# A change to a kernel

A Trainium2 kernel in raw Bass. Each change is traced through the code before it is run; then its result is given, and at the end why.

## The inputs

From the reference program:

~~~python
kernel_name = 'mk_adj_preln_d4_adj_r2_ff6ac5'
~~~

The reference program's inputs, by name, type and shape:

~~~text
x: float32 [8, 1024, 128]
adj: int32 [1024, 1024]
L0_gnn_Wq: float32 [128, 128]
L0_gnn_bq: float32 [128]
L0_gnn_Wk: float32 [128, 128]
L0_gnn_bk: float32 [128]
L0_gnn_Wv: float32 [128, 128]
L0_gnn_bv: float32 [128]
L0_gnn_Wo: float32 [128, 128]
L0_gnn_bo: float32 [128]
L0_gnn_gamma: float32 [128]
L0_gnn_beta: float32 [128]
L1_gnn_W: float32 [128, 128]
L1_gnn_a: float32 [256, 1]
L2_gnn_W: float32 [128, 128]
L2_gnn_a: float32 [256, 1]
L3_gnn_mlp1_w: float32 [128, 256]
L3_gnn_mlp1_b: float32 [256]
L3_gnn_mlp2_w: float32 [256, 128]
L3_gnn_mlp2_b: float32 [128]
L3_gnn_W_fc: float32 [256, 256]
L3_gnn_a_fc: float32 [512, 1]
L3_gnn_W_hand: float32 [128, 128]
L3_gnn_a_hand: float32 [256, 1]
~~~

## The kernel

This version passes the check below. Parts that the changes do not touch are left out, as marked.

~~~python
import math
from contextlib import ExitStack
import concourse.bass as bass
from concourse import mybir
F32 = mybir.dt.float32
F32R = mybir.dt.float32r
BF16 = mybir.dt.bfloat16
I32 = mybir.dt.int32
ALU = mybir.AluOpType
ACT = mybir.ActivationFunctionType
AX_X = mybir.AxisListType.X
P = 128
# ... lines 13 to 16 left out
def nth(b, per, k):
    return b * per + k
# ... lines 19 to 27 left out
    def wait_apart(self, eng, sem, value):
        eng.wait_ge(sem, value)
        eng.sem_inc(self.passed, 1)
# ... lines 31 to 37 left out
def pipelined(eng, batches, step, lead):
    looped = batches - lead
    assert looped % 2 == 0 and looped >= 2
    with eng.Fori(0, looped // 2) as pair:
        for s in (0, 1):
            step(pair * 2 + s, s, pair, lead)
    for b in range(looped, batches):
        step(b, b % 2, b // 2, batches - 1 - b)
def masks_phase(nc, adj, clip_high, edge_bias, ident, NT, N):
    with ExitStack() as ctx:
        ph = Phase(nc, ctx, "high" if clip_high is not None else "bias")
# ... lines 49 to 99 left out
class Norm:
    def __init__(self, ph, NT, F, buffers=2):
        self.ph, self.NT, self.F = ph, NT, F
# ... lines 103 to 117 left out
        self.y_made = ph.sem("ln_y_made")
    def vector(self, dve, b, s, turn):
        self.statistics(dve, b, s, turn)
        self.scale(dve, b, s)
    def statistics(self, dve, b, s, turn):
        NT = self.NT
        dve.wait_ge(self.x_here[s], nth(turn, 16, 16))
        for t in range(NT):
            dve.bn_stats(self.stats[:, t, :], self.x[:, s, t, :]).then_inc(self.stats_made, 1)
        self.ph.wait_apart(dve, self.stats_made, nth(b, NT, NT))
        for t in range(NT):
            dve.bn_aggr(self.mv[:, t, :], self.stats[:, t, :]).then_inc(self.mv_made, 1)
        dve.wait_ge(self.mv_made, nth(b, NT, NT))
        dve.tensor_scalar(self.var_eps[:], self.mv[:, :, 1], LN_EPS, None, ALU.add).then_inc(self.eps_added, 1)
    def scale(self, dve, b, s):
        NT = self.NT
        dve.wait_ge(self.rstd_made, nth(b, 1, 1))
        for t in range(NT):
            dve.tensor_scalar(self.y[:, t, :], self.x[:, s, t, :], self.mv[:, t, 0:1], self.rstd[:, t:t + 1],
                              ALU.subtract, ALU.mult).then_inc(self.y_made, 1)
# ... lines 138 to 144 left out
    def gpsimd(self, pool, b):
        pool.wait_ge(self.eps_added, nth(b, 1, 1))
        pool.tensor_tensor(self.rstd[:], self.var_eps[:], self.minus_half[:], ALU.pow).then_inc(self.rstd_made, 1)
def gat_phase(nc, tag, B, N, F, edge_bias, ident, W, a, x_in, x_out, kind, resid=None, hT_in=None):
    NT = N // P
    HB = NT // 2
# ... lines 151 to 153 left out
    with ExitStack() as ctx:
        ph = Phase(nc, ctx, tag)
# ... lines 156 to 160 left out
        ln = Norm(ph, NT, F, buffers=1)
# ... lines 162 to 182 left out
        v = ph.sb("v", [P, 2, HB, F])
        vneg = ph.sb("vneg", [P, 2, HB, F])
        vexp = ph.sb("vexp", [P, 2, HB, F])
        res = ph.sb("res", [P, 2, HB, F])
# ... lines 187 to 190 left out
        acc = ph.ps("acc", [P, 2, HB, F])
# ... lines 192 to 209 left out
        prT_made = ph.sem("prT_made")
        weighed = ph.sem("weighed")
        rden_made = ph.sem("rden_made")
        v_made = ph.sem("v_made")
# ... lines 214 to 221 left out
        JOBS = 5 if normed else 4
# ... lines 223 to 228 left out
        def _(sp):
# ... lines 230 to 232 left out
            def load(b, s):
                sp.dma_start(x[:, s, :, :], rows(x_in, b)).then_inc(x_here[s], 16)
                if not normed:
                    sp.dma_start(rs[:, s, :, :], rows(resid, b)).then_inc(rs_here[s], 16)
            def load_input(b):
                first = isinstance(b, int) and b == 0
                if normed:
                    if not first:
                        ph.wait_apart(sp, ln.y_made, nth(b, NT, 0))
                    sp.dma_start(ln.x[:, 0, :, :], rows(x_in, b)).then_inc(ln.x_here[0], 16)
                else:
                    if not first:
                        ph.wait_apart(sp, work_full, nth(b, JOBS, 0))
                    sp.dma_start(hT[:], hT_in[b]).then_inc(hT_here, 16)
            load_input(0)
            load(0, 0)
            load_input(1)
            load(1, 1)
            load_input(2)
            def step(b, s, pair, left):
                for k in range(2):
                    ph.wait_apart(sp, res_made, nth(b, 2, k + 1))
                    sp.dma_start(rows(x_out, b)[:, k * HB:(k + 1) * HB, :], res[:, k, :, :]).then_inc(stored[k], 16)
                    if k == 0 and left >= 3:
                        load_input(b + 3)
                if left >= 2:
                    load(b + 2, s)
            pipelined(sp, B, step, 4)
            for k in range(2):
                sp.wait_ge(stored[k], 16 * B + 16)
        @block.gpsimd
        def _(pool):
            pool.sem_inc(weighed, 2)
            pool.sem_inc(prT_made, 2)
            pool.sem_inc(v_made, NT)
# ... lines 268 to 272 left out
            if normed:
# ... lines 274 to 276 left out
                def step(b, s, pair, left):
                    if left >= 2:
                        ln.gpsimd(pool, b + 2)
                pipelined(pool, B, step, 2)
        @block.vector
        def _(dve):
# ... lines 283 to 320 left out
            def divide(b, s, k):
                if k == 0:
                    dve.wait_ge(pr_made, nth(b, NT, NT))
                    dve.reciprocal(rden[:], den[:, s, :]).then_inc(rden_made, 1)
                    dve.wait_ge(rden_made, nth(b, 1, 1) + 1)
                dve.wait_ge(weighed, nth(b, NT, (k + 1) * HB) + 2)
                dve.wait_ge(stored[k], nth(b, 16, 16))
                for q in range(HB):
                    t = k * HB + q
                    dve.tensor_scalar(v[:, k, q, :], acc[:, k, q, :], rden[:, t:t + 1], None,
                                      ALU.mult).then_inc(v_made, 1)
                dve.wait_ge(v_made, nth(b, NT, (k + 1) * HB) + NT)
                if kind != "plain":
                    dve.tensor_scalar(vneg[:, k, :, :], v[:, k, :, :], 0.0, None, ALU.min).then_inc(vneg_made, 1)
            def post(b, s, half, k):
                xs = x[:, s, k * HB:(k + 1) * HB, :]
                if k == 0:
                    dve.wait_ge(x_here[s], nth(half, 16, 16))
# ... lines 339 to 349 left out
                if k == 0:
                    dve.wait_ge(rs_here[s], nth(half, 16, 16))
                dve.scalar_tensor_tensor(out=vneg[:, k, :, :], in0=v[:, k, :, :], scalar=-1.0,
                                         in1=rs[:, s, k * HB:(k + 1) * HB, :], op0=ALU.add,
# ... lines 354 to 357 left out
            def norm(b):
                if not isinstance(b, int) or b > 0:
                    dve.wait_ge(work_full, nth(b, JOBS, 1 - JOBS))
                ln.scale(dve, b, 0)
            if normed:
                ln.statistics(dve, 0, 0, 0)
                norm(0)
                ln.statistics(dve, 1, 0, 1)
                norm(1)
# ... lines 367 to 373 left out
            def step(b, s, pair, left):
                if left >= 2 and normed:
                    ln.statistics(dve, b + 2, 0, b + 2)
                if left >= 1:
                    for t in range(1, 3):
                        t_tile(b + 1, t)
                if left >= 2 and normed:
                    norm(b + 2)
                if left >= 1:
                    for t in range(3, NT):
                        t_tile(b + 1, t)
                divide(b, s, 0)
                if left >= 2:
                    maxima(b + 2, 0, 3)
                post(b, s, pair, 0)
                if left >= 2:
# ... lines 390 to 392 left out
                divide(b, s, 1)
                post(b, s, pair, 1)
            pipelined(dve, B, step, 2)
        @block.scalar
        def _(act):
            whole = work[:].rearrange("p a n -> p (a n)")
            def take_hT(b):
                if normed:
                    act.wait_ge(work_full, nth(b, JOBS, 1))
                    act.activation(hT[:], whole, ACT.Relu).then_inc(hT_made, 1)
            def take_s2(b):
                act.wait_ge(work_full, nth(b, JOBS, JOBS - 3))
# ... lines 405 to 407 left out
                act.activation(s2row4[:], whole, ACT.Copy, scale=4.0).then_inc(s2_made, 1)
            def take_H(b, s):
                for i, (t0, n) in enumerate(H_JOBS):
                    act.wait_ge(work_full, nth(b, JOBS, JOBS - 2 + i))
                    act.activation(H[:, s, t0:t0 + n, :],
                                   work[:, i % 2, 0:n * FE].rearrange("p (t f) -> p t f", t=n),
                                   ACT.Copy).then_inc(H_made, 1)
            def exps(b, s, t):
# ... lines 416 to 422 left out
                act.activation(pr[:, t, :], t_buf[:, t % TB, :], ACT.Exp, bias=shift[:, t:t + 1], scale=SLOPE,
                               accum_out=den[:, s, t:t + 1]).then_inc(pr_made, 1)
            def evac(b, t):
                act.wait_ge(turn_done, nth(b, NT, t + 1))
                act.wait_ge(weighed, nth(b, NT, t + 1))
                act.activation(prT[:, t % 2, :, :].rearrange("p a n -> p (a n)"), turned[:, t % 2, :],
                               ACT.Copy).then_inc(prT_made, 1)
# ... lines 430 to 441 left out
            take_hT(0)
            take_s2(0)
            take_H(0, 0)
            for t in range(NT):
                exps(0, 0, t)
            take_hT(1)
            take_s2(1)
            take_H(1, 1)
            evac(0, 0)
            evac(0, 1)
            def step(b, s, pair, left):
                for what in ORDER.split():
# ... lines 454 to 456 left out
                    elif what[0] == "n" and left >= 1:
# ... lines 458 to 460 left out
                    elif what[0] == "x" and left >= 1:
                        exps(b + 1, 1 - s, n)
                    elif what == "h" and left >= 2:
                        take_hT(b + 2)
                    elif what == "s" and left >= 2:
                        take_s2(b + 2)
                    elif what == "H" and left >= 2:
                        take_H(b + 2, s)
            pipelined(act, B, step, 2)
        @block.tensor
        def _(pe):
# ... lines 472 to 476 left out
            def turn_y(b):
                if normed:
                    pe.wait_ge(ln.y_made, nth(b, NT, NT))
# ... lines 480 to 505 left out
            def turn(b, t):
                pe.wait_ge(pr_made, nth(b, NT, t + 1))
                pe.wait_ge(prT_made, nth(b, NT, t + 1))
# ... lines 509 to 511 left out
            def weigh(b, s, t):
                k, q = t // HB, t % HB
                pe.wait_ge(prT_made, nth(b, NT, t + 1) + 2)
                if q == 0:
                    pe.wait_ge(v_made, nth(b, NT, (k + 1) * HB))
                for j in range(NT):
                    last = pe.matmul(acc[:, k, q, :], prT[:, t % 2, j, :], H[:, s, j, 0:F], start=(j == 0),
                                     stop=(j == NT - 1))
                last.then_inc(weighed, 1)
# ... lines 521 to 524 left out
            def step(b, s, pair, left):
                turn(b, 0)
                for t in range(NT):
                    if t + 1 < NT:
                        turn(b, t + 1)
                    if left >= 2 and t == 3:
                        turn_y(b + 2)
                    if left >= 2 and t == 4:
                        s2_product(b + 2)
                    weigh(b, s, t)
                if left >= 2:
                    H_products(b + 2)
            pipelined(pe, B, step, 2)
def fc_phase(nc, tag, B, N, F, ident, mlp1_w, mlp1_b, W, a, mlp2_w, mlp2_b, x_in, hT_out, h_out):
    NT = N // P
    HB = NT // 2
    W2 = 2 * F
    with ExitStack() as ctx:
        ph = Phase(nc, ctx, tag)
        ln = Norm(ph, NT, F)
        w1 = ph.sb("w1", [P, W2])
        b1 = ph.sb("b1", [P, 2])
        w_in = ph.sb("w_in", [P, 2, W2])
        wT = ph.sb("wT", [P, 2, W2])
        a_in = ph.sb("a_in", [P, 2, 2])
        wx = ph.sb("wx", [P, 2, W2 + 1])
        wa1 = ph.sb("wa1", [P, 2, 1])
        wa1_wide = ph.sb("wa1_wide", [P, 2, P])
        w2 = ph.sb("w2", [P, 2, F])
        b2 = ph.sb("b2", [P, 1])
        minus1 = ph.sb("minus1", [P, 1])
        hT = ph.sb("hT", [P, N])
        o1T = ph.sb("o1T", [P, 2, 2, N])
        H = ph.sb("H", [P, 2, NT, W2 + 2])
        f2max = ph.sb("f2max", [P, 1])
        G = ph.sb("G", [P, 1])
        mG8 = ph.sb("mG8", [P, 1])
        mG2 = ph.sb("mG2", [P, 1])
        E = ph.sb("E", [P, NT])
        D = ph.sb("D", [P, NT])
        F_raw = ph.sb("F_raw", [P, N])
        F_row = ph.sb("F_row", [P, N])
        prT = ph.sb("prT", [P, 2, NT, N])
        rden = ph.sb("rden", [P, NT])
        v = ph.sb("v", [P, 2, HB, W2])
        vexp = ph.sb("vexp", [P, 2, HB, W2])
        g = ph.sb("g", [P, 2, HB, W2])
        g2T = ph.sb("g2T", [P, 2, N])
        o2T = ph.sb("o2T", [P, 2, 512])
        o2 = ph.sb("o2", [P, 2, HB, F])
        work = ph.ps("work", [P, 2, 512])
        acc = ph.ps("acc", [P, 2, 512])
        gT_ps = ph.ps("gT_ps", [P, 2, 512])
        m2_ps = ph.ps("m2_ps", [P, 512])
        nat_ps = ph.ps("nat_ps", [P, HB, F])
        w_here = ph.sem("w_here")
        w_turned = ph.sem("w_turned")
        wT_made = ph.sem("wT_made")
        wa_done = ph.sem("wa_done")
        wa_copied = ph.sem("wa_copied")
        wext_made = ph.sem("wext_made")
        ones_made = ph.sem("ones_made")
        work_full = ph.sem("work_full")
        hT_made = ph.sem("hT_made")
        o1_made = ph.sem("o1_made")
        H_made = ph.sem("H_made")
        f2max_made = ph.sem("f2max_made")
        G_made = ph.sem("G_made")
        mG_made = ph.sem("mG_made")
        ED_made = ph.sem("ED_made")
        F_made = ph.sem("F_made")
        F_cut = ph.sem("F_cut")
        prT_made = ph.sem("prT_made")
        acc_done = ph.sem("acc_done")
        rden_made = ph.sem("rden_made")
        v_made = ph.sem("v_made")
        vneg_made = ph.sem("vneg_made")
        exp1_made = ph.sem("exp1_made")
        exp2_made = ph.sem("exp2_made")
        g_made = ph.sem("g_made")
        gT_done = ph.sem("gT_done")
        g2T_made = ph.sem("g2T_made")
        m2_done = ph.sem("m2_done")
        o2T_made = ph.sem("o2T_made")
        nat_done = ph.sem("nat_done")
        o2_made = ph.sem("o2_made")
        o2T_stored = [ph.sem("o2T_stored0"), ph.sem("o2T_stored1")]
# ... lines 612 to 617 stand in the diff
        def _(sp):
            def load(b, s):
                sp.dma_start(ln.x[:, s, :, :], rows(x_in, b)).then_inc(ln.x_here[s], 16)
            load(0, 0)
            sp.dma_start(w_in[:], W.rearrange("(c p) n -> p c n", p=P)).then_inc(w_here, 16)
            for k in range(2):
                for c in range(2):
                    sp.dma_start(a_in[:, c, k:k + 1], a[k * W2 + c * P:k * W2 + (c + 1) * P, :]).then_inc(w_here, 16)
            sp.dma_start(w1[:], mlp1_w).then_inc(w_here, 16)
            for c in range(2):
                sp.dma_start(b1[:, c:c + 1], mlp1_b[c * P:(c + 1) * P].rearrange("(p o) -> p o", o=1)).then_inc(w_here, 16)
# ... lines 629 to 644 stand in the diff
        @block.gpsimd
        def _(pool):
            for s_, n in ((g2T_made, 2), (v_made, 2), (gT_done, 2), (m2_done, 2), (o2T_made, 1), (nat_done, 2),
                          (o2_made, 1), (o2T_stored[0], 16), (o2T_stored[1], 16), (o2_stored[0], 16),
                          (o2_stored[1], 16)):
                pool.sem_inc(s_, n)
            pool.memset(minus1[:], -1.0).then_inc(ones_made, 1)
            for s_ in range(2):
                pool.memset(H[:, s_, :, W2 + 1:W2 + 2], 1.0).then_inc(ones_made, 1)
            ln.gpsimd_consts(pool)
            def reduce_G(b):
                ph.wait_apart(pool, f2max_made, nth(b, 1, 1))
                pool.partition_all_reduce(G[:], f2max[:], P, bass.bass_isa.ReduceOp.max).then_inc(G_made, 1)
            ln.gpsimd(pool, 0)
# ... lines 659 to 668 stand in the diff
            dve.wait_ge(w_here, 16 * 10)
            dve.wait_ge(w_turned, 1)
            dve.tensor_copy(wT[:].rearrange("p c (e m) -> p c e m", e=2),
                            work[:, 0, :].rearrange("p (c e m) -> p c e m", c=2, e=2)).then_inc(wT_made, 1)
            dve.tensor_copy(wx[:, :, 1:W2 + 1], w_in[:]).then_inc(wext_made, 1)
            dve.wait_ge(wa_done, 1)
            for c in range(2):
                dve.tensor_copy(wa1[:, c, :], work[:, 1, 2 * c:2 * c + 1]).then_inc(wa_copied, 1)
                dve.tensor_copy(wx[:, c, 0:1], work[:, 1, 2 * c + 1:2 * c + 2]).then_inc(wext_made, 1)
# ... lines 678 to 687 stand in the diff
                    dve.wait_ge(G_made, nth(b, 1, 0))
                dve.tensor_reduce(f2max[:], H[:, s, :, 0], AX_X, ALU.max).then_inc(f2max_made, 1)
            def minus_G(b):
                dve.wait_ge(G_made, nth(b, 1, 1))
                if not isinstance(b, int) or b > 0:
                    dve.wait_ge(F_made, nth(b, 1, 0))
                dve.tensor_scalar(mG8[:], G[:], -(1.0 - SLOPE), None, ALU.mult).then_inc(mG_made, 1)
                dve.tensor_scalar(mG2[:], G[:], -SLOPE, None, ALU.mult).then_inc(mG_made, 1)
            def cut_F(b):
                dve.wait_ge(F_made, nth(b, 1, 1))
                if not isinstance(b, int) or b > 0:
                    dve.wait_ge(prT_made, nth(b, NT, 0))
                dve.tensor_scalar(F_row[:], F_raw[:], 1.0, None, ALU.min).then_inc(F_cut, 1)
                dve.wait_ge(F_cut, nth(b, 1, 1))
                dve.wait_ge(ED_made, nth(b, 2, 2))
            def probs(b, s, j0, j1):
                for j in range(j0, j1):
                    dve.tensor_scalar(prT[:, s, j, :], F_row[:], E[:, j:j + 1], D[:, j:j + 1], ALU.max,
                                      ALU.mult).then_inc(prT_made, 1)
            def divide(b, t):
                dve.wait_ge(acc_done, nth(b, NT, t + 1))
                dve.reciprocal(rden[:, t:t + 1], acc[:, t % 2, W2:W2 + 1]).then_inc(rden_made, 1)
                dve.wait_ge(rden_made, nth(b, NT, t + 1))
                dve.tensor_scalar(v[:, t // HB, t % HB, :], acc[:, t % 2, 0:W2], rden[:, t:t + 1], None,
                                  ALU.mult).then_inc(v_made, 1)
            def negative(b, k):
                dve.wait_ge(v_made, nth(b, NT, (k + 1) * HB) + 2)
                dve.tensor_scalar(vexp[:, k, :, :], v[:, k, :, :], 0.0, None, ALU.min).then_inc(vneg_made, 1)
            def positive(b, k):
                dve.wait_ge(exp2_made, nth(b, 2, k + 1))
                dve.wait_ge(gT_done, nth(b, 2, k + 1))
                dve.scalar_tensor_tensor(out=g[:, k, :, :], in0=v[:, k, :, :], scalar=0.0, in1=vexp[:, k, :, :],
                                         op0=ALU.max, op1=ALU.add).then_inc(g_made, 1)
            def add_o1(b, s, k):
                dve.wait_ge(gT_done, nth(b, 2, k + 1) + 2)
                dve.wait_ge(m2_done, nth(b, 2, k + 1))
# ... lines 724 to 760 stand in the diff
            two = lambda ap: ap.rearrange("p a n -> p (a n)")
            def take_hT(b):
                act.wait_ge(work_full, nth(b, JOBS, 1))
                act.activation(hT[:], two(work[:]), ACT.Relu).then_inc(hT_made, 1)
            def take_o1(b, s, c):
                act.wait_ge(work_full, nth(b, JOBS, 2 + c))
                if c == 0 and (not isinstance(b, int) or b > 0):
                    act.wait_ge(g2T_made, nth(b, 2, 0))
                act.activation(o1T[:, s, c, :], two(work[:]), ACT.Relu, bias=b1[:, c:c + 1]).then_inc(o1_made, 1)
            def take_H(b, s, i):
                act.wait_ge(work_full, nth(b, JOBS, 4 + i))
                act.activation(H[:, s, 2 * i:2 * i + 2, 0:W2 + 1], work[:, :, 0:W2 + 1], ACT.Copy).then_inc(H_made, 1)
            def exp_f2(b, s):
                act.wait_ge(mG_made, nth(b, 2, 2))
                if not isinstance(b, int) or b > 0:
                    act.wait_ge(prT_made, nth(b, NT, 0))
                act.activation(E[:], H[:, s, :, 0], ACT.Exp, bias=mG8[:], scale=1.0 - SLOPE).then_inc(ED_made, 1)
                act.activation(D[:], H[:, s, :, 0], ACT.Exp, bias=mG2[:], scale=SLOPE).then_inc(ED_made, 1)
            def exp_f1(b):
                act.wait_ge(work_full, nth(b, JOBS, 8))
                if not isinstance(b, int) or b > 0:
                    act.wait_ge(F_cut, nth(b, 1, 0))
                act.activation(F_raw[:], two(work[:]), ACT.Exp, bias=mG8[:], scale=-(1.0 - SLOPE)).then_inc(F_made, 1)
            def elu_exps(b, k):
                act.wait_ge(vneg_made, nth(b, 2, k + 1))
                act.activation(vexp[:, k, :, :], vexp[:, k, :, :], ACT.Exp).then_inc(exp1_made, 1)
                act.wait_ge(exp1_made, nth(b, 2, k + 1))
                act.activation(vexp[:, k, :, :], vexp[:, k, :, :], ACT.Exp, bias=minus1[:]).then_inc(exp2_made, 1)
            def take_o2T(b, k):
                act.wait_ge(m2_done, nth(b, 2, k + 1) + 2)
                act.wait_ge(o2T_stored[k], nth(b, 16, 16))
                act.wait_ge(nat_done, nth(b, 2, k + 1))
                act.activation(o2T[:, k, :], m2_ps[:], ACT.Relu, bias=b2[:]).then_inc(o2T_made, 1)
            def take_o2(b, k):
                act.wait_ge(nat_done, nth(b, 2, k + 1) + 2)
                act.wait_ge(o2_stored[k], nth(b, 16, 16))
                act.activation(o2[:, k, :, :], nat_ps[:], ACT.Copy).then_inc(o2_made, 1)
            act.wait_ge(w_here, 16 * 10)
            act.wait_ge(ones_made, 3)
            take_hT(0)
            take_o1(0, 0, 0)
            take_o1(0, 0, 1)
            for i in range(4):
# ... lines 804 to 829 stand in the diff
            pe.wait_ge(w_here, 16 * 10)
            for e in range(2):
                for c in range(2):
                    last = pe.transpose(work[:, 0, (2 * e + c) * P:(2 * e + c + 1) * P], w_in[:, c, e * P:(e + 1) * P],
                                        ident[:])
            last.then_inc(w_turned, 1)
            pe.wait_ge(wT_made, 1)
            for c in range(2):
                for e in range(2):
                    last = pe.matmul(work[:, 1, 2 * c:2 * c + 2], wT[:, e, c * P:(c + 1) * P], a_in[:, e, :],
                                     start=(e == 0), stop=(e == 1))
            last.then_inc(wa_done, 1)
            pe.wait_ge(wext_made, 5)
            pe.wait_ge(ones_made, 3)
            def job(b, s, n):
                if n == 0:
                    pe.wait_ge(ln.y_made, nth(b, NT, NT))
                    if not isinstance(b, int) or b > 0:
                        pe.wait_ge(F_made, nth(b, 1, 0))
                    for t in range(NT):
                        last = pe.transpose(work[:, t // 4, (t % 4) * P:(t % 4 + 1) * P], ln.y[:, t, :], ident[:])
                elif n in (1, 2):
                    pe.wait_ge(hT_made, nth(b, 1, 1))
                    if n == 2:
                        pe.wait_ge(o1_made, nth(b, 2, 1))
                    c = n - 1
                    for k in range(2):
                        last = pe.matmul(work[:, k, :], w1[:, c * P:(c + 1) * P], hT[:, k * 512:(k + 1) * 512],
                                         start=True, stop=True)
                elif n < 7:
                    i = n - 3
                    if i == 0:
                        pe.wait_ge(o1_made, nth(b, 2, 2))
                    else:
                        pe.wait_ge(H_made, nth(b, 4, i))
                    for q in range(2):
                        t = 2 * i + q
                        for c in range(2):
                            last = pe.matmul(work[:, q, 0:W2 + 1], o1T[:, s, c, t * P:(t + 1) * P], wx[:, c, :],
                                             start=(c == 0), stop=(c == 1))
                else:
                    pe.wait_ge(H_made, nth(b, 4, 4))
                    for k in range(2):
                        for c in range(2):
# ... lines 874 to 887 stand in the diff
                for q in range(HB):
                    for c in range(2):
                        last = pe.transpose(gT_ps[:, c, q * P:(q + 1) * P], g[:, k, q, c * P:(c + 1) * P], ident[:])
                last.then_inc(gT_done, 1)
            def mlp2(b, k):
                pe.wait_ge(g2T_made, nth(b, 2, k + 1) + 2)
                pe.wait_ge(o2T_made, nth(b, 2, k) + 1)
                for c in range(2):
                    last = pe.matmul(m2_ps[:], w2[:, c, :], g2T[:, c, k * 512:(k + 1) * 512], start=(c == 0),
                                     stop=(c == 1))
                last.then_inc(m2_done, 1)
            def turn_o2(b, k):
                pe.wait_ge(o2T_made, nth(b, 2, k + 1) + 1)
                pe.wait_ge(o2_made, nth(b, 2, k) + 1)
                for q in range(HB):
                    last = pe.transpose(nat_ps[:, q, :], o2T[:, k, q * P:(q + 1) * P], ident[:])
# ... lines 904 to 925 stand in the diff
            10: [("k", 0)], 11: [("k", 1)]}
    FINISH = {3: [("R", 3), ("R", 0)], **{u: [("R", u)] for u in (2, *range(4, 16))}}
    FINISH_TAIL = {1: [("R", 1)]}
    LATE_TAIL = {0: [("O", 0), ("O", 1)]}
    R_ORDER = [1, 2, 3, 0] + list(range(4, 16))
    def __init__(self, B):
        self.B = B
    def does(self, b):
        if not isinstance(b, int):
            return True, True, True
        return b + 1 < self.B, 1 <= b <= self.B, b >= 2
    def at(self, b, u):
        prep, finish, _ = self.does(b)
        return (self.PREP.get(u, []) if prep else []) + (self.FINISH.get(u, []) if finish else [])
    def tail(self, b, u):
        _, finish, late = self.does(b)
        return (self.LATE_TAIL.get(u, []) if late else []) + (self.FINISH_TAIL.get(u, []) if finish else [])
    def order(self, b):
        return [j for u in range(16) for j in self.at(b, u) + self.tail(b, u)]
    def half_before(self, b):
        if isinstance(b, int) and (b <= 2 or b >= self.B - 1):
            return sum(len(self.order(i)) for i in range(-1, b)) // 2
        full = len(self.order(2)) // 2
        return (b - 2) * full + self.half_before(2)
    def index(self, b, job):
        return self.order(b).index(job)
    def bank(self, b, job):
        return self.index(b, job) % 2
    def count(self, b, job):
        return self.half_before(b) * 2 + (self.index(b, job) + 1)
    def uses(self, b, job):
        return self.half_before(b) + (self.index(b, job) // 2 + 1)
def attention_phase(nc, tag, B, N, F, heads, clip_high, ident, Wq, bq, Wk, bk, Wv, bv, Wo, bo, gamma, beta, x_in,
                    h_scratch, x_out):
    NT = N // P
    D = F // heads
    HALF = 512
    UN = 2 * NT
    SCALE = 1.0 / math.sqrt(D)
    jobs = Jobs(B)
    with ExitStack() as ctx:
        ph = Phase(nc, ctx, tag)
        ln = Norm(ph, NT, F, buffers=1)
        wT = ph.sb("wT", [P, 4, F])
        bias_q = ph.sb("bias_q", [P, 1])
        bias_k = ph.sb("bias_k", [P, 1])
        rows_in = ph.sb("rows_in", [P, 4, F])
        hot = ph.sb("hot", [P, 3 * UN])
        pick = ph.sb("pick", [P, UN, P], F32R)
        hT = ph.sb("hT", [P, N])
        hi = ph.sb("hi", [P, N], F32R)
        lo = ph.sb("lo", [P, N], F32R)
        qs = ph.sb("qs", [P, 2, heads, N], F32R)
        ks = ph.sb("ks", [P, 2, heads, N], F32R)
        vn = ph.sb("vn", [P, 2, NT, F])
        wt = ph.sb("wt", [P, 2, heads, HALF])
        ctxu = ph.sb("ctxu", [P, UN + 1, HALF])
        rec_hi = ph.sb("rec_hi", [P, HALF], F32R)
        rec_lo = ph.sb("rec_lo", [P, HALF], F32R)
        part = ph.sb("part", [P, 2, HALF])
        rec = hT[:, 0:HALF]
        total = ph.sb("total", [P, 2, HALF])
        z = ph.sb("z", [P, NT, F])
        w_in = z[:, 0:4, :]
        z_stats = ph.sb("z_stats", [P, NT, 6])
        z_mv = ph.sb("z_mv", [P, NT, 2])
        z_eps = ph.sb("z_eps", [P, NT])
        z_rstd = ph.sb("z_rstd", [P, NT])
        z_nmr = ph.sb("z_nmr", [P, NT])
        xe = ph.sb("xe", [P, NT, F])
        scores = ph.ps("scores", [P, heads, HALF])
        ctx_ps = ph.ps("ctx_ps", [P, HALF])
        sums = ph.ps("sums", [P, HALF])
        work = ph.ps("work", [P, 2, HALF])
        w_here = ph.sem("w_here")
        w_turned = ph.sem("w_turned")
        wT_made = ph.sem("wT_made")
        consts_zeroed = ph.sem("consts_zeroed")
# ... lines 1004 to 1043 left out
        def run_slots(eng, slot):
            for b in range(2):
                slot(b, b % 2, *jobs.does(b))
            with eng.Fori(0, (B - 4) // 2) as pair:
                for s in range(2):
                    slot(pair * 2 + (2 + s), s, True, True, True)
            for b in range(B - 2, B + 2):
                slot(b, b % 2, *jobs.does(b))
        def ahead(b):
            return not isinstance(b, int) or b + 2 < B
# ... lines 1054 to 1056 left out
        def _(sp):
            def load(b):
                sp.dma_start(ln.x[:, 0, :, :], rows(x_in, b)).then_inc(ln.x_here[0], 16)
            def store_h(b):
                ph.wait_apart(sp, ln.y_made, nth(b, NT, NT))
# ... lines 1062 to 1071 left out
            load(0)
# ... lines 1073 to 1079 left out
            load(1)
            stack(-1, 0, "q")
            stack(-1, 0, "k")
            def slot(b, s, prep, finish, late):
                if prep:
                    store_h(b + 1)
                    if ahead(b):
                        load(b + 2)
# ... lines 1088 to 1100 left out
            sp.wait_ge(stored, 16 * B)
# ... lines 1102 to 1149 left out
        def _(dve):
# ... lines 1151 to 1172 left out
            def do_job(job, b, s):
                kind, k = job
                if kind == "turn":
                    return
                bank = jobs.bank(b, job)
# ... lines 1178 to 1186 left out
                dve.wait_ge(work_full, jobs.count(b, job))
# ... lines 1188 to 1217 left out
            ln.statistics(dve, 0, 0, 0)
# ... lines 1219 to 1222 left out
            ln.statistics(dve, 1, 0, 1)
# ... lines 1224 to 1226 left out
            def slot(b, s, prep, finish, late):
                for u in range(UN):
# ... lines 1229 to 1234 left out
                    if isinstance(b, int) and b >= B:
# ... lines 1236 to 1244 left out
                    if u == 13 and ahead(b):
                        ln.statistics(dve, b + 2, 0, b + 2)
# ... lines 1247 to 1252 left out
        def _(act):
            def exps(b, u, p):
# ... lines 1255 to 1257 left out
                act.activation(wt[:, u % 2, 2 * p:2 * p + 2, :], scores[:, 2 * p:2 * p + 2, :], ACT.Exp,
                               scale=SCALE).then_inc(exp_made, 1)
# ... lines 1260 to 1266 left out
            def normalise(b):
# ... lines 1268 to 1271 left out
                for t in range(NT):
                    act.activation(ln.y[:, t, :], ln.x[:, 0, t, :], ACT.Relu, bias=ln.nmr[:, t:t + 1],
                                   scale=ln.rstd[:, t:t + 1]).then_inc(ln.y_made, 1)
            def normalise_z(b):
                act.wait_ge(z_nmr_made, nth(b, 1, 1))
                for t in range(NT):
                    act.activation(z[:, t, :], z[:, t, :], ACT.Identity, bias=z_nmr[:, t:t + 1],
                                   scale=z_rstd[:, t:t + 1]).then_inc(z_normed, 1)
            def do_job(job, b):
                kind, k = job
# ... lines 1282 to 1284 left out
                bank = jobs.bank(b, job)
                act.wait_ge(work_full, jobs.count(b, job))
# ... lines 1287 to 1306 left out
            def slot(b, s, prep, finish, late):
                attend = not isinstance(b, int) or b < B
# ... lines 1309 to 1328 left out
        def _(pe):
# ... lines 1330 to 1361 left out
            def do_job(job, b):
                kind, k = job
                cols = slice(k * HALF, (k + 1) * HALF)
                i, bank = jobs.index(b, job), jobs.bank(b, job)
# ... lines 1366 to 1368 left out
                if kind == "turn":
                    if k == 0:
                        pe.wait_ge(ln.y_made, nth(b + 1, NT, NT))
# ... lines 1372 to 1399 left out
            def slot(b, s, prep, finish, late):
                attend = not isinstance(b, int) or b < B
# ... lines 1402 to 1413 left out
def program(nc, x, adj, L0, L1, L2, L3, out):
    B, N, F = x.shape
    NT = N // P
    x1 = nc.dram_tensor("x1", (B, N, F), F32).ap()
    x2 = nc.dram_tensor("x2", (B, N, F), F32).ap()
    x3 = nc.dram_tensor("x3", (B, N, F), F32).ap()
    h0 = nc.dram_tensor("h0", (B, N, F), F32).ap()
    o2 = nc.dram_tensor("o2", (B, N, F), F32).ap()
    o2T = nc.dram_tensor("o2T", (B, F, N), F32).ap()
    mlp1_w, mlp1_b, mlp2_w, mlp2_b, W_fc, a_fc, W_hand, a_hand = L3
    with ExitStack() as ctx:
        ident = ctx.enter_context(nc.sbuf_tensor("ident", [P, P], F32))
        with ExitStack() as first:
            clip_high = first.enter_context(nc.sbuf_tensor("clip_high", [P, NT, N], F32))
            masks_phase(nc, adj, clip_high, None, ident, NT, N)
            attention_phase(nc, "att", B, N, F, HEADS, clip_high, ident, *L0, x, h0, x1)
        edge_bias = ctx.enter_context(nc.sbuf_tensor("edge_bias", [P, NT, N], BF16))
        masks_phase(nc, adj, None, edge_bias, ident, NT, N)
        gat_phase(nc, "gat1", B, N, F, edge_bias, ident, *L1, x1, x2, "elu")
        gat_phase(nc, "gat2", B, N, F, edge_bias, ident, *L2, x2, x3, "plain")
        fc_phase(nc, "fc", B, N, F, ident, mlp1_w, mlp1_b, W_fc, a_fc, mlp2_w, mlp2_b, x3, o2T, o2)
        gat_phase(nc, "hand", B, N, F, edge_bias, ident, W_hand, a_hand, x3, out, "hand", o2, o2T)
# ... lines 1436 to 1456 left out
~~~

## The check

Each version is built for the chip and then run in the instruction-level simulator with its race detector on. The run must end, and the outputs must be finite and agree with the reference within bounds. A version can fail by a data race, a semaphore race, a deadlock, NaN or inf, wrong values, a read of memory that it has not written, or a refusal by the build. The simulator fills memory that was never written with NaN and refuses most reads of bytes that still belong to an earlier tile.

## Change 1, to the kernel above

~~~diff
--- before.py
+++ after.py
@@ -612,6 +612,7 @@
         o2_stored = [ph.sem("o2_stored0"), ph.sem("o2_stored1")]
         block = ctx.enter_context(nc.Block())
         JOBS = 8
+        TURN_AT = 7
         def rows(dram, b):
             return dram[b].rearrange("(t p) f -> p t f", p=P)
         @block.sync
@@ -629,16 +630,18 @@
             sp.dma_start(w2[:], mlp2_w.rearrange("(c p) n -> p c n", p=P)).then_inc(w_here, 16)
             sp.dma_start(b2[:], mlp2_b.rearrange("(p o) -> p o", o=1)).then_inc(w_here, 16)
             load(1, 1)
+            sp.wait_ge(ln.y_made, nth(0, NT, NT))
+            load(2, 0)
             def step(b, s, pair, left):
-                if left >= 2:
-                    ph.wait_apart(sp, ln.y_made, nth(b, NT, NT))
-                    load(b + 2, s)
+                if left >= 3:
+                    ph.wait_apart(sp, ln.y_made, nth(b + 1, NT, NT))
+                    load(b + 3, 1 - s)
                 for k in range(2):
                     ph.wait_apart(sp, o2T_made, nth(b, 2, k + 1) + 1)
                     sp.dma_start(hT_out[b][:, k * 512:(k + 1) * 512], o2T[:, k, :]).then_inc(o2T_stored[k], 16)
                     ph.wait_apart(sp, o2_made, nth(b, 2, k + 1) + 1)
                     sp.dma_start(rows(h_out, b)[:, k * HB:(k + 1) * HB, :], o2[:, k, :, :]).then_inc(o2_stored[k], 16)
-            pipelined(sp, B, step, 2)
+            pipelined(sp, B, step, 4)
             for k in range(2):
                 sp.wait_ge(o2T_stored[k], 16 * B + 16)
                 sp.wait_ge(o2_stored[k], 16 * B + 16)
@@ -659,10 +662,10 @@
             ln.gpsimd(pool, 1)
             reduce_G(0)
             def step(b, s, pair, left):
+                if left >= 2:
+                    ln.gpsimd(pool, b + 2)
                 if left >= 1:
                     reduce_G(b + 1)
-                if left >= 2:
-                    ln.gpsimd(pool, b + 2)
             pipelined(pool, B, step, 2)
         @block.vector
         def _(dve):
@@ -678,10 +681,10 @@
             dve.wait_ge(wa_copied, 2)
             for c in range(2):
                 dve.tensor_copy(wa1_wide[:, c, :], wa1[:, c, :].broadcast_to([P, P])).then_inc(wext_made, 1)
-            def norm(b, s, half):
+            def norm(b, s):
                 if not isinstance(b, int) or b > 0:
                     dve.wait_ge(work_full, nth(b, JOBS, 1 - JOBS))
-                ln.vector(dve, b, s, half)
+                ln.scale(dve, b, s)
             def top_f2(b, s):
                 dve.wait_ge(H_made, nth(b, 4, 4))
                 if not isinstance(b, int) or b > 0:
@@ -724,37 +727,45 @@
                 dve.scalar_tensor_tensor(out=g2T[:, :, k * 512:(k + 1) * 512], in0=gT_ps[:], scalar=-1.0,
                                          in1=o1T[:, s, :, k * 512:(k + 1) * 512], op0=ALU.add,
                                          op1=ALU.add).then_inc(g2T_made, 1)
-            norm(0, 0, 0)
-            norm(1, 1, 0)
+            for b in range(2):
+                ln.statistics(dve, b, b, 0)
+                norm(b, b)
             top_f2(0, 0)
             minus_G(0)
             cut_F(0)
             probs(0, 0, 0, NT)
+            divide(0, 0)
+            divide(0, 1)
             def step(b, s, pair, left):
-                more = left >= 1
-                for t in range(HB):
-                    divide(b, t)
+                more, n, o = left >= 1, b + 1, 1 - s
+                divide(b, 2)
+                if left >= 2:
+                    ln.statistics(dve, b + 2, s, pair + 1)
+                divide(b, 3)
                 negative(b, 0)
+                if left >= 2:
+                    norm(b + 2, s)
                 divide(b, 4)
                 positive(b, 0)
+                if more:
+                    top_f2(n, o)
                 divide(b, 5)
-                if more:
-                    top_f2(b + 1, 1 - s)
-                divide(b, 6)
                 add_o1(b, s, 0)
                 if more:
-                    minus_G(b + 1)
+                    minus_G(n)
+                    cut_F(n)
+                    probs(n, o, 0, HB)
+                divide(b, 6)
+                if more:
+                    probs(n, o, HB, NT)
                 divide(b, 7)
                 negative(b, 1)
                 if more:
-                    cut_F(b + 1)
-                    probs(b + 1, 1 - s, 0, HB)
+                    divide(n, 0)
                 positive(b, 1)
                 if more:
-                    probs(b + 1, 1 - s, HB, NT)
+                    divide(n, 1)
                 add_o1(b, s, 1)
-                if left >= 2:
-                    norm(b + 2, s, pair + 1)
             pipelined(dve, B, step, 2)
         @block.scalar
         def _(act):
@@ -804,26 +815,29 @@
                 take_H(0, 0, i)
             exp_f2(0, 0)
             exp_f1(0)
+            take_hT(1)
+            take_o1(1, 1, 0)
             def step(b, s, pair, left):
                 more, n, o = left >= 1, b + 1, 1 - s
                 if more:
-                    take_hT(n)
-                    take_o1(n, o, 0)
                     take_o1(n, o, 1)
                     take_H(n, o, 0)
                     take_H(n, o, 1)
+                    take_H(n, o, 2)
                 elu_exps(b, 0)
                 if more:
-                    take_H(n, o, 2)
                     take_H(n, o, 3)
                     exp_f2(n, o)
+                    exp_f1(n)
                 take_o2T(b, 0)
-                if more:
-                    exp_f1(n)
                 take_o2(b, 0)
                 elu_exps(b, 1)
                 take_o2T(b, 1)
+                if left >= 2:
+                    take_hT(b + 2)
                 take_o2(b, 1)
+                if left >= 2:
+                    take_o1(b + 2, s, 0)
             pipelined(act, B, step, 2)
         @block.tensor
         def _(pe):
@@ -874,14 +888,16 @@
                             last = pe.matmul(work[:, k, :], wa1_wide[:, c, :], o1T[:, s, c, k * 512:(k + 1) * 512],
                                              start=(c == 0), stop=(c == 1))
                 last.then_inc(work_full, 1)
-            def weigh(b, s, t):
-                if t == 0:
-                    pe.wait_ge(prT_made, nth(b, NT, NT))
-                pe.wait_ge(v_made, nth(b, NT, t + 1))
-                for j in range(NT):
+            def weigh(b, s, t, half):
+                if half == 0:
+                    pe.wait_ge(v_made, nth(b, NT, t + 1))
+                for j in range(half * HB, (half + 1) * HB):
+                    if t == 0:
+                        pe.wait_ge(prT_made, nth(b, NT, j + 1))
                     last = pe.matmul(acc[:, t % 2, 0:W2 + 1], prT[:, s, j, t * P:(t + 1) * P],
                                      H[:, s, j, 1:W2 + 2], start=(j == 0), stop=(j == NT - 1))
-                last.then_inc(acc_done, 1)
+                if half == 1:
+                    last.then_inc(acc_done, 1)
             def turn_g(b, k):
                 pe.wait_ge(g_made, nth(b, 2, k + 1))
                 pe.wait_ge(g2T_made, nth(b, 2, k) + 2)
@@ -904,22 +920,36 @@
                 last.then_inc(nat_done, 1)
             for n in range(JOBS):
                 job(0, 0, n)
+            for t in range(2):
+                for half in range(2):
+                    weigh(0, 0, t, half)
+            job(1, 1, 0)
+            job(1, 1, 1)
             def step(b, s, pair, left):
                 more = left >= 1
-                if more:
-                    job(b + 1, 1 - s, 0)
-                for t in range(NT):
-                    weigh(b, s, t)
-                    if more and t + 1 < JOBS:
-                        job(b + 1, 1 - s, t + 1)
-                    if t == 5:
+                for i in range(2 * (NT - 2)):
+                    weigh(b, s, 2 + i // 2, i % 2)
+                    if more and i + 2 < JOBS:
+                        job(b + 1, 1 - s, i + 2)
+                    if i == TURN_AT:
                         turn_g(b, 0)
-                    if t == 6:
+                    if i == TURN_AT + 3:
                         mlp2(b, 0)
                 turn_o2(b, 0)
+                if more:
+                    weigh(b + 1, 1 - s, 0, 0)
+                    weigh(b + 1, 1 - s, 0, 1)
                 turn_g(b, 1)
+                if more:
+                    weigh(b + 1, 1 - s, 1, 0)
                 mlp2(b, 1)
+                if more:
+                    weigh(b + 1, 1 - s, 1, 1)
+                if left >= 2:
+                    job(b + 2, s, 0)
                 turn_o2(b, 1)
+                if left >= 2:
+                    job(b + 2, s, 1)
             pipelined(pe, B, step, 2)
 class Jobs:
     PREP = {3: [("turn", 0)], 4: [("turn", 1)], 5: [("q", 0)], 6: [("q", 1)], 7: [("v", 0)], 8: [("v", 1)],
~~~

### Trace

1. The hunks in order, taking N=1024, NT=8, HB=4, W2=256, the sizes the code's indices imply.
 - JOBS: adds `TURN_AT = 7`.
 - SP: a third `ln.x` load before the loop, `load(b + 3, 1 - s)` in it, lead 4.
 - Pool: `ln.gpsimd` now runs before `reduce_G`.
 - DVE `norm`: `statistics` is split from `scale`; touches `mv`, `stats`, `y`.
 - DVE step: `divide(n, 0)` and `divide(n, 1)` move into step b; `probs`, `cut_F`, `top_f2` and `norm` move. Touches `acc`, `v`, `prT`, `acc_done`, `v_made`, `g2T_made`.
 - ACT: `take_hT` and `take_o1(.., 0)` run one step ahead; `exp_f1` moves earlier.
 - PE `weigh`: split in halves, with per-j `prT_made` waits.
 - PE step: jobs 0 and 1 and weighs 0 and 1 of the next batches move into the tail.

2. SP. Does a load overwrite rows still being read? `load(2, 0)` waits `ln.y_made` at 8, so batch 0 has been scaled. Step 0 waits 16 before `load(3, 1)`. Each slot is reloaded after its last reader, because `y_made` comes from `scale`, which follows `bn_stats`. With lead 4 the last looped step still has left >= 4 and the tail has left 3, 2, 1, 0; the guard `left >= 3` stops at batch B-1. Closed.

3. `mv` and `y`. `statistics(b + 2)` no longer sits behind the `work_full` wait. Could it overwrite `mv` under `scale(b + 1)`? It follows `divide(b, 2)`, which waits `acc_done` for weigh(b, 2). PE issues that after job(b+1, 0), which waited `y_made` at 8(b+1)+8, so `scale(b + 1)` has finished. For b=0, job(1, 1, 0) precedes weigh(0, .., 2). The y write stays behind `work_full` >= 8(b+2)-7, job 0 of b+1. In the prologue, `statistics(1)` follows `scale(0)` on DVE alone. DVE's queue is strict FIFO by the Trainium skill's PSUM page, and the in-between wait on `stats_made` at 16 is for increments issued after `scale(0)`. No failure found there.

4. Pool order. DVE runs `statistics(b + 2)`, then `norm(b + 2)`, which needs `rstd_made`, then `top_f2(n)`. Pool takes `ln.gpsimd(b + 2)` first and `reduce_G` second. The orders agree.

5. `acc` banks. `weigh` waits `v_made` >= 8b+t+1; with the preset of 2 that is t-1 divides of batch b, so divide t-2 has finished with the same bank. For weigh(n, 0): 8n+1 = 8b+9, meaning divide(b, 6). For weigh(n, 1): 8b+10, divide(b, 7). Other matmuls between the halves go to `work`, `m2_ps`, `gT_ps`, other banks, so the accumulation group is not cleared. Closed.

6. `prT` and `H` slots. `probs(n, o)` writes the slot of batch b-1, whose weighs DVE saw finish through divide(b-1, 7). `take_H(n, o)` waits for job 3 or later of n, issued after weigh(b-1, 7); matmuls complete in program order, per the Trainium skill's TensorE page. Closed.

7. `o1T`. `take_o1(b + 2, s, 0)` waits `g2T_made` >= 2(b+2) = 2b+4. Preset 2 plus two `add_o1` per batch makes that `add_o1(b, s, 1)`, the last reader of the slot. The prologue call for batch 1 waits for 2, which the preset meets. Safe memory, but it makes ACT wait for the end of DVE's step.

8. First part of step 0 on all engines. PE: weigh(0, 2) up to i=7, jobs 2 to 7 of batch 1 at i=0..5. `turn_g(0, 0)` at i=7 needs `positive(0, 0)`, which needs divide(0, 4), weigh at i=5: available. `mlp2(0, 0)` at i=10 needs `add_o1(0, 0)`; before it DVE has `top_f2(1)`, needing take_H(1, 3) from job 6 at i=4, and divide 5, weigh at i=7. `minus_G`, `exp_f2`, `exp_f1`, `cut_F` then follow with job 7 at i=5. Progress up to here.

9. The tails. Does each engine's order fit the others'? PE prints:
 `turn_g(b, 1)`, `weigh(b + 1, 1 - s, 1, 0)`, `mlp2(b, 1)`, `weigh(b + 1, 1 - s, 1, 1)`.
 DVE prints: `positive(b, 1)`, `divide(n, 1)`, `add_o1(b, s, 1)`.
 `mlp2` begins with `pe.wait_ge(g2T_made, nth(b, 2, k + 1) + 2)`. For b=0, k=1 the value is 4. `g2T_made` starts at 2; `add_o1(0, 0, 0)` makes it 3; only `add_o1(0, 0, 1)` makes it 4.
 `divide(1, 1)` begins with `dve.wait_ge(acc_done, nth(b, NT, t + 1))` = 10. `acc_done` has no preset. Batch 0 gives 8, weigh(1, 0) gives 9, and the tenth comes from weigh(1, 1) only under `if half == 1: last.then_inc(acc_done, 1)`.

10. Could another increment break this? The `acc_done` increment sits only in `weigh`, and the `g2T_made` increments are Pool's preset and `add_o1`. The second half of weigh(1, 1) is behind `mlp2(0, 1)` in PE's stream; `add_o1(0, 0, 1)` is behind `divide(1, 1)` in DVE's stream. Each engine waits in its own sequencer, so neither stream can pass its wait. PE holds at `g2T_made` 3 < 4, DVE at `acc_done` 9 < 10. The cycle is closed and independent of timing.

11. The old order had `add_o1(b, s, 1)` before any divide of the next batch, so that edge is new. `divide(n, 0)` is harmless: weigh(n, 0) lies before `turn_g(b, 1)` and needs only divide(b, 6) and the first probs. ACT also stops: `take_o2T(0, 1)` waits for `m2_done` of `mlp2(0, 1)`.

12. Weighing: the memory hand-offs traced above hold, and no earlier race or wrong value was found before step 0's tail. The certain fault is the PE and DVE cycle in the first trip of the fc loop, on every schedule. Forecast: the fc phase stops for ever in batch 0.

Verdict before the run: it deadlocks (chance of passing: 2 in 100).

### Result

The version deadlocked.

~~~text
DeadlockException: Deadlock detected!
simulate(): machine quiescent with 8 timeline(s) still parked — deadlock:
  Core 0: PE waits for DVE, DVE waits for PE.
  The program has branches, so an instruction said to be still to come may never run.
  Core 0: PE is stuck at I-11591 (EventSemaphore, just before kernel.py:912): fc_g2T_made (Sem136) is 3 and must be >= 4. DVE I-10717 (TensorScalarPtr, kernel.py:727) adds 1 on each pass of its loop, and DVE is stuck in that loop at I-10771; 7 more instructions would add to it.
  Core 0: DVE is stuck at I-10771 (Reciprocal, kernel.py:712): fc_acc_done (Sem128) is 9 and must be >= 10. PE I-11417 (Matmult, kernel.py:897) adds 1 on each pass of its loop, and PE is stuck in that loop at I-11591; 29 more instructions would add to it.
  Core 0: SP is stuck at I-10347 (EventSemaphore, just before kernel.py:641): fc_o2T_made (Sem138) is 2 and must be >= 3. ACT I-11117 (Activation, kernel.py:804) adds 1 on each pass of its loop, and ACT is stuck in that loop at I-11131; 7 more instructions would add to it.
  Core 0: ACT is stuck at I-11131 (EventSemaphore, just before kernel.py:804): fc_m2_done (Sem137) is 3 and must be >= 4. PE I-11527 (Matmult, kernel.py:912) adds 1 on each pass of its loop, and PE is stuck in that loop at I-11591; 7 more instructions would add to it.
  Core 0: PL is stuck at I-10506 (TensorTensor, kernel.py:147): fc_ln_eps_added (Sem105) is 3 and must
~~~

## Trying a fix

Step 9 found this: PE at `fc_g2T_made` 3 < 4 and DVE at `fc_acc_done` 9 < 10 are its closed cycle. `divide(n, 1)` ahead of `add_o1(b, s, 1)` is at fault; putting it behind keeps PE's new interleaving. SP and ACT wait downstream; the PL line is cut.

~~~diff
--- before.py
+++ after.py
@@ -764,7 +764,7 @@
                     divide(n, 0)
                 positive(b, 1)
+                add_o1(b, s, 1)
                 if more:
                     divide(n, 1)
-                add_o1(b, s, 1)
             pipelined(dve, B, step, 2)
         @block.scalar
~~~

`add_o1(b, s, 1)` then needs only `turn_g(b, 1)` and an older `mlp2`, both ahead of PE's wait, so `mlp2(b, 1)` and the second half of `weigh(n, 1)` follow and release `divide(n, 1)`. No count changes, and `divide` keeps its order over t. The next batch's `weigh` at t=2 needs only `divide(n, 0)`. The remaining risk is a race or wrong value in later trips that the early stop hid; the printed waits suggest none. Chance of passing: 88 in 100.

The patched version passed the check.

The run confirms that every step of the phase now ends, and the check found no second fault behind the early stop; the patched version was not run on a chip. The patch cures the cycle with one moved call and no added wait. It gives up `divide(n, 1)` in the gap between `positive(b, 1)` and `add_o1(b, s, 1)`. Issuing the second half of `weigh(n, 1)` before `mlp2(b, 1)` on PE would also break the cycle, at the price of PE's interleaving.

## Why change 1 failed

The deciding rule comes from the code: an increment must not stand behind, in its own engine's stream, a wait that needs the waiter's later work. Before the change DVE divided no tile of the next batch until its next step, after `add_o1(b, s, 1)`, so no wait for a next-batch `weigh` stood ahead of that call. A chip would hang too; the Trainium skill's hang page lists an unsatisfiable set of semaphore waits as a cause.

The trace in hindsight. The forecast was right, and steps 9 and 10 decided it. Step 11 is false where it says weigh(n, 0) "needs only divide(b, 6) and the first probs". Both halves stand before `turn_g(b, 1)`, and the j loop waits up to `prT_made` nth(n, 8, 8), so all eight probs of n are needed. The finding survives, because DVE issues both `probs` calls before `divide(b, 7)`. Step 5 also lists `gT_ps` among the banks written between the two halves, but each `turn_g` stands after a second half and before the next tile's first half; its conclusion holds. The result settles that step 0 reaches its tail, as step 8 said, and the patched version supports that `divide(n, 0)` before `positive(b, 1)` is harmless.

To carry over. When a software pipeline moves next-batch work into the current batch's tail, line up the tails of the engines that wait on each other and check that each wait's last increment is not issued behind a wait that needs the waiter's later work, directly or through another engine. Where a matmul group is split, count the increment at its second half.
